# A change to a kernel

A Trainium2 kernel in raw Bass. Each change is traced through the code before it is run; then its result is given, and at the end why.

## The inputs

From the reference program:

~~~python
kernel_name = 'mk_recurrent_d1_jaxref_r8_3ca12a'
~~~

The reference program's inputs, by name, type and shape:

~~~text
L0_attn_x: float32 [8, 512, 128]
L0_attn_ln1_w: float32 [128]
L0_attn_ln1_b: float32 [128]
L0_attn_in_proj_w: float32 [644, 128]
L0_attn_conv_w: float32 [384, 4]
L0_attn_conv_b: float32 [384]
L0_attn_dt_bias: float32 [4]
L0_attn_A_log: float32 [4]
L0_attn_D: float32 [4]
L0_attn_norm_w: float32 [256]
L0_attn_out_proj_w: float32 [128, 256]
L0_attn_ln2_w: float32 [128]
L0_attn_ln2_b: float32 [128]
L0_attn_mlp_w1: float32 [512, 128]
L0_attn_mlp_b1: float32 [512]
L0_attn_mlp_w2: float32 [128, 512]
L0_attn_mlp_b2: float32 [128]
L0_ffn_n1_w: float32 [128]
L0_ffn_n2_w: float32 [128]
L0_ffn_wq: float32 [128, 128]
L0_ffn_wk: float32 [128, 128]
L0_ffn_wv: float32 [128, 128]
L0_ffn_wo: float32 [128, 128]
L0_ffn_qn_w: float32 [8]
L0_ffn_kn_w: float32 [8]
L0_ffn_gate_w: float32 [4, 128]
L0_ffn_e0_up: float32 [256, 128]
L0_ffn_e0_down: float32 [128, 256]
L0_ffn_e1_w1: float32 [256, 128]
L0_ffn_e1_w2: float32 [256, 128]
L0_ffn_e1_down: float32 [128, 256]
L0_ffn_e2_l1: float32 [256, 128]
L0_ffn_e2_l2: float32 [256, 256]
L0_ffn_e2_l3: float32 [256, 256]
L0_ffn_e2_l4: float32 [128, 256]
L0_ffn_e3_down: float32 [128, 128]
L0_ffn_e3_up: float32 [256, 128]
L0_ffn_e3_out: float32 [128, 256]
~~~

## The kernel

This version passes the check below. Parts that the changes do not touch are left out, as marked.

~~~python
from contextlib import ExitStack
import concourse.bass as bass
from concourse import mybir
F32 = mybir.dt.float32
F32R = mybir.dt.float32r
BF16 = mybir.dt.bfloat16
ALU = mybir.AluOpType
ACT = mybir.ActivationFunctionType
AX = mybir.AxisListType
P = 128
B, L, D = 8, 512, 128
T = L // P
NH, HP, NS = 4, 64, 64
DI = NH * HP
CONV = DI + 2 * NS
TAPS = 4
AH, HD = 16, 8
G = 4
# ... lines 19 to 21 left out
EPS = 1e-5
EPS_RMS = 1.1920929e-07
# ... lines 24 to 30 stand in the diff
                  ("gate", E), ("e0u", 256), ("e3a", 128), ("e2a", 256), ("w1", 512),
                  ("e3b", 256), ("e2b", 512), ("e2c", 512), ("e1a", 256), ("e1b", 256),
# ... lines 33 to 42 left out
def build(nc, x, weights, vectors, rows, consts, out):
    with ExitStack() as ctx:
# ... lines 45 to 48 left out
        per, lead, made = {}, {}, []
        def signal(name, per_round, ahead=0):
            sem = ctx.enter_context(nc.semaphore(name))
            per[sem.name], lead[sem.name] = per_round, ahead
            made.append(sem)
            return sem
        def at(sem, r, k):
            return (r + 2 + lead[sem.name]) * per[sem.name] + k
        W = sb("W", [P, W_TOTAL])
        vec = sb("vec", [P, V_TOTAL])
        row = sb("row", [P, R_TOTAL])
# ... lines 60 to 62 left out
        after = cst[:, 2 * P:3 * P]
        ones = cst[:, 3 * P:4 * P]
        future = cst[:, 4 * P:5 * P]
        before = cst[:, 5 * P:5 * P + 16].rearrange("p (e f) -> p e f", e=E)
        identb = sb("identb", [P, P], BF16)
        maskb = sb("maskb", [P, P], BF16)
# ... lines 69 to 92 left out
        qT = sb("qT", [P, G, L], F32R)
        kT = sb("kT", [P, G, L], F32R)
        va = sb("va", [P, T, AH, 32])
        mx = sb("mx", [P, T, G, 4])
        mhl = sb("mhl", [P, G, T, 4, 2])
        mT = sb("mT", [8, 2, L], F32R)
        pr = sb("pr", [P, 4, 2, L])
# ... lines 100 to 113 left out
        dec = sb("dec", [P, 3, T, NH])
        rs = sb("rs", [P, 2, NH, P])
        es = sb("es", [P, 2, NH, P])
        gm = sb("gm", [P, 2, P])
        wm = sb("wm", [P, 2, NH, P])
        xdt = sb("xdt", [P, 2, DI])
        xw = sb("xw", [P, 2, DI])
# ... lines 121 to 124 left out
        yz = sb("yz", [P, 2, DI])
        junk = sb("junk", [P, 2, DI])
        yss = sb("yss", [P, T])
# ... lines 128 to 144 left out
        share = pr[:].rearrange("p a h l -> p (a h) l")
        hm, h0, h2c = share[:, 0:4], share[:, 4:6], share[:, 6:8]
        h2a = rs[:].rearrange("p k h t -> p k (h t)")
        h2b = es[:].rearrange("p k h t -> p k (h t)")
        h1a = wm[:].rearrange("p k h t -> p k (h t)")
        h1 = sb("h1", [P, 2, L])
        h3a = sb("h3a", [P, L])
        h3b = sb("h3b", [P, 2, L])
# ... lines 153 to 158 stand in the diff
        wh_loaded = signal("wh_loaded", 0)
        wt_loaded = signal("wt_loaded", 0)
# ... lines 161 to 163 left out
        m_moved = [signal(f"m_moved{g}", 4 * 16) for g in range(G)]
# ... lines 165 to 168 left out
        pool_passed = signal("pool_passed", 0)
# ... lines 170 to 175 left out
        ot_ps = signal("ot_ps", G - 1)
# ... lines 177 to 183 left out
        qkT_ps = signal("qkT_ps", 2 * G)
        s_ps = signal("s_ps", G * UNITS)
        mT_ps = signal("mT_ps", G)
        e_ps = signal("e_ps", G * UNITS)
        pv_ps = signal("pv_ps", G * UNITS)
        cum_ps = signal("cum_ps", 1)
        seg_ps = signal("seg_ps", T)
        xt_ps = signal("xt_ps", T)
        y_ps = signal("y_ps", T)
        hn_ps = signal("hn_ps", T - 1)
# ... lines 194 to 200 left out
        ry_sb = signal("ry_sb", 2)
# ... lines 202 to 209 left out
        x2ss_sb = signal("x2ss_sb", 1)
# ... lines 211 to 219 left out
        dec_sb = signal("dec_sb", 1)
        seg_sb = signal("seg_sb", T)
        p_sb = signal("p_sb", G * UNITS)
        oT_sb = signal("oT_sb", G)
        yss_sb = signal("yss_sb", T)
# ... lines 225 to 230 left out
        ao_sb = signal("ao_sb", 2 * (G - 1))
# ... lines 232 to 246 left out
        mx_sb = signal("mx_sb", G * UNITS)
# ... lines 248 to 253 left out
        xdt_sb = signal("xdt_sb", T)
        gm_sb = signal("gm_sb", T)
        wm_sb = signal("wm_sb", T)
        yc_sb = signal("yc_sb", 2 * (T - 1))
        yz_sb = signal("yz_sb", T)
# ... lines 259 to 266 left out
        pm_sb = signal("pm_sb", G * UNITS)
        xw_sb = signal("xw_sb", T - 1)
        rn_sb = signal("rn_sb", 8, 1)
# ... lines 270 to 277 stand in the diff
                sp_e.sem_inc(sem, per[sem.name])
            sp_e.dma_start(xin[:], x[0].rearrange("(t p) c -> p t c", p=P)).then_inc(x_loaded, 16)
# ... lines 280 to 284 left out
            sp_e.sem_inc(xres_loaded, 16)
            sp_e.sem_inc(out_stored, 16)
# ... lines 287 to 321 left out
        def _(pe):
            def mm(o, lhsT, rhs, start=True, stop=True):
                return pe.matmul(o, lhsT, rhs, start=start, stop=stop, skip_group_check=True)
# ... lines 325 to 328 left out
            def prep_a(r):
                pe.wait_ge(xab_sb, at(xab_sb, r, 1))
                pe.wait_ge(seg_sb, at(seg_sb, r, T))
                transposes(R[1], lambda t: xa[:, t, :]).then_inc(xaT_ps, 1)
# ... lines 333 to 358 stand in the diff
                if g >= 2:
                    pe.wait_ge(seg_sb, at(seg_sb, r, g))
                for t in range(T):
# ... lines 362 to 392 stand in the diff
                    if g == 0:
# ... lines 394 to 404 stand in the diff
                pe.wait_ge(yz_sb, at(yz_sb, r, g + 1))
                for t in range(T):
                    i = pe.transpose(R[3][:, t * P:(t + 1) * P], oT[:, g % 2, t * P:(t + 1) * P], ident)
                i.then_inc(ot_ps, 1)
            def cumulate(r):
                pe.wait_ge(dt_sb, at(dt_sb, r, 15))
                pe.wait_ge(mx_sb, at(mx_sb, r, 2 * UNITS - 1))
                flat = dta[:].rearrange("p c h -> p (c h)")
                for n, lhs in enumerate((upto, after, ones)):
                    i = mm(S[0][:, 0, 16 * n:16 * n + 16], lhs, flat)
                i.then_inc(cum_ps, 1)
            def segments(r, c):
                pe.wait_ge(rs_sb, at(rs_sb, r, c + 1))
                if c == 0:
                    pe.wait_ge(moe_sb, at(moe_sb, r, 4 * E))
                elif c == 1:
                    pe.wait_ge(h_sb, at(h_sb, r, 1))
                else:
                    pe.wait_ge(h_sb, at(h_sb, r, 2 * c - 1))
                mm(R[1][:, :], after, rs[:, c % 2].rearrange("p h t -> p (h t)")).then_inc(seg_ps, 1)
            def scan_inputs(r, c):
# ... lines 426 to 434 left out
                mm(R[2][:, 3 * P:4 * P], xact[0:NS, 2, s], cT[:, s]).then_inc(xt_ps, 1)
            def scan_outputs(r, c):
                s = slice(c * P, (c + 1) * P)
                pe.wait_ge(wm_sb, at(wm_sb, r, c + 1))
                pe.wait_ge(xdt_sb, at(xdt_sb, r, c + 1))
                if c == 0:
                    pe.wait_ge(moe_sb, at(moe_sb, r, 2 * E))
                else:
                    pe.wait_ge(h_sb, at(h_sb, r, 2 * c - 1))
                    pe.wait_ge(ao_sb, at(ao_sb, r, 2 * c))
# ... lines 445 to 451 left out
            def new_state(r, c):
                pe.wait_ge(xw_sb, at(xw_sb, r, c + 1))
                pe.wait_ge(gm_sb, at(gm_sb, r, c + 1))
                pe.wait_ge(seg_sb, at(seg_sb, r, c + 1))
                if c >= 1:
                    pe.wait_ge(mT_sb, at(mT_sb, r, c + 2))
                mm(R[1][0:NS, 0:DI], btok[:, c % 2, :], xw[:, c % 2, :]).then_inc(hn_ps, 1)
            def turn_y(r, c):
                pe.wait_ge(yz_sb, at(yz_sb, r, c + 1))
                pe.wait_ge(gm_sb, at(gm_sb, r, c + 1))
                for n in range(2):
                    i = pe.transpose(R[2][:, n * P:(n + 1) * P], yz[:, c % 2, n * P:(n + 1) * P], ident)
                i.then_inc(yT_ps, 1)
# ... lines 465 to 519 left out
            def stage_b(r, tail, head):
# ... lines 521 to 570 left out
                if head:
                    for n in range(2 * G):
# ... lines 573 to 576 left out
                        elif n % 2 == 0:
# ... lines 578 to 580 left out
                        transposes(bank(n % 4),
                                   lambda t: tokqk[:, t, n % 2, 4 * (n // 2):4 * (n // 2) + 4, :]
# ... lines 583 to 589 stand in the diff
                m_unit(0)
                if tail:
                    up(r, 4, "e2a", 1, x_in)
                m_unit(1)
                if tail:
                    up(r, 5, "w1", 0, [x1T[:]])
                m_unit(2)
                if tail:
                    up(r, 6, "w1", 1, [x1T[:]])
                m_unit(3)
# ... lines 600 to 604 left out
                m_unit(5)
                if tail:
                    up(r, 9, "e2b", 0, [h2a[:, 0], h2a[:, 1]], 5)
                m_unit(6)
                if tail:
                    up(r, 10, "e2b", 1, [h2a[:, 0], h2a[:, 1]])
                m_unit(7)
                if tail:
                    up(r, 11, "w1", 2, [x1T[:]])
                m_unit(8)
                if tail:
                    up(r, 12, "w1", 3, [x1T[:]])
# ... lines 617 to 645 stand in the diff
                    for t in range(T):
                        for n in range(4):
                            i = mm(R[0][:, t * P:(t + 1) * P], hm[:, n, t * P:(t + 1) * P],
                                   w("w2")[:, n * D:(n + 1) * D], n == 0, n == 3)
                    i.then_inc(mlp_ps, 1)
                if head:
                    ring_free(r, 21)
                    turn_maxima(r, 1, R[1])
                    cumulate(r)
# ... lines 655 to 702 stand in the diff
                pe.sem_inc(sem, per[sem.name])
# ... lines 704 to 719 left out
        def _(act):
# ... lines 721 to 729 left out
            def evac_maxima(r, g, o):
                act.wait_ge(mT_ps, at(mT_ps, r, g + 1))
                if g < 2:
                    act.wait_ge(m_moved[g + 2], at(m_moved[g + 2], r, 0))
                else:
                    act.wait_ge(m_moved[g - 2], at(m_moved[g - 2], r, 64))
                act.activation(mT[:, g % 2, :], o[0:8, :], ACT.Copy).then_inc(mT_sb, 1)
            def evac_values(r, g):
                act.wait_ge(pv_ps, at(pv_ps, r, UNITS * (g + 1)))
                if g == 1:
                    act.wait_ge(ot3_ps, at(ot3_ps, r, 1))
                else:
                    act.wait_ge(ot_ps, at(ot_ps, r, g - 1 if g else 0))
                act.activation(oT[:, g % 2, :], R[0][:, :], ACT.Copy).then_inc(oT_sb, 1)
            def evac_y(r, c):
                act.wait_ge(yT_ps, at(yT_ps, r, c + 1))
                act.wait_ge(op_ps, at(op_ps, r, 1))
                for n in range(2):
                    i = act.activation(yT[:, n, c * P:(c + 1) * P], R[2][:, n * P:(n + 1) * P], ACT.Copy,
                                       scale=vec[:, V_NORM + n:V_NORM + n + 1])
                i.then_inc(yT_sb, 1)
            def evac_a(r):
                act.wait_ge(xaT_ps, at(xaT_ps, r, 1))
                act.wait_ge(z_ps, at(z_ps, r, T))
                act.activation(xaT[:], R[1][:, :], ACT.Identity, bias=vec[:, V_LN1B:V_LN1B + 1],
                               scale=vec[:, V_LN1W:V_LN1W + 1]).then_inc(xaT_sb, 1)
# ... lines 756 to 775 left out
            def stage_b(r, tail, head):
# ... lines 777 to 791 left out
                if tail:
# ... lines 793 to 797 left out
                    for t in range(T):
                        i = act.activation(junk[:, t // 2, t % 2 * D:t % 2 * D + D], x2[:, t, :], ACT.Square,
                                           accum_out=x2ss[:, t:t + 1])
# ... lines 801 to 823 left out
                if head:
# ... lines 825 to 827 left out
                    act.activation(sp[:, 2], sp[:, 1], ACT.Exp, scale=-1.0).then_inc(spe_sb, 1)
                if tail:
                    act.wait_ge(gate_sb, at(gate_sb, r, 6))
                    act.wait_ge(wts_sb, at(wts_sb, r, 0))
                    act.activation(gt[:, 5], gt[:, 4], ACT.Exp).then_inc(gexp_sb, 1)
                if head:
                    act.wait_ge(e_ps, at(e_ps, r, 0))
                    for g in range(G):
                        act.wait_ge(qkT_ps, at(qkT_ps, r, 2 * g + 1))
                        act.activation(qT[:, g, :], bank(2 * g % 4), ACT.Copy).then_inc(qT_sb, 1)
                if tail:
                    act.wait_ge(moe_ps, at(moe_ps, r, 0))
                    act.wait_ge(pv_ps, at(pv_ps, r, 0))
                    act.wait_ge(seg_ps, at(seg_ps, r, 0))
                    act.wait_ge(wm_sb, at(wm_sb, r, 0))
# ... lines 843 to 869 left out
                if head:
                    act.wait_ge(z_sb, at(z_sb, r, T))
# ... lines 872 to 885 stand in the diff
                act.activation(gs[:], x2[:], ACT.Exp, scale=-1.0).then_inc(gs_sb, 1)
            def stage_a(r, tail):
# ... lines 888 to 890 left out
                act.wait_ge(yc_sb, at(yc_sb, r, 0))
# ... lines 892 to 922 stand in the diff
            for sem in act_sems:
                act.sem_inc(sem, per[sem.name])
            for sem in (ry_sb, r2_sb, r3_sb, aoT_sb, x2ss_sb, xfT_sb, x1T_sb, gexp_sb, act_up, gs_sb):
                act.sem_inc(sem, per[sem.name])
# ... lines 927 to 929 left out
            act.activation(neg_a[:], row[:, R_ALOG:R_ALOG + NH], ACT.Exp).then_inc(act_set, 1)
            evac_a(-2)
# ... lines 932 to 939 left out
            negative_exp(B - 1)
        @block.vector
        def _(dve):
# ... lines 943 to 945 left out
            def values(r, g, turned, done):
                view = R[3][:, :].rearrange("p (t j x) -> p t j x", t=T, j=4)
                dve.wait_ge(turned, at(turned, r, g + 1 if g < 3 else 1))
                dve.wait_ge(aoT_ps, at(aoT_ps, r, 1 if g < 3 else 0))
                dve.reciprocal(rden[:], view[:, :, :, HD]).then_inc(done, 1)
                dve.wait_ge(done, at(done, r, 2 * g + 1 if g < 3 else 1))
# ... lines 952 to 963 stand in the diff
                dve.tensor_copy(mhl[:, g, :, :, 0].bitcast(F32R), mx[:, :, g, :]).then_inc(mhl_sb, 1)
                dve.wait_ge(mhl_sb, at(mhl_sb, r, 2 * g + 1))
                tt(mhl[:, g, :, :, 1], mx[:, :, g, :], mhl[:, g, :, :, 0],
                   ALU.subtract).then_inc(mhl_sb, 1)
            def conv_taps(r, n, taps):
                for k in taps:
                    wk = vcol(V_CONVW + TAPS * n + k)
                    if k == TAPS - 1:
                        ts(cv[:, n], xc[:, n, k:k + L], wk, vcol(V_CONVB + n), ALU.mult,
# ... lines 973 to 977 left out
            def stats(r):
                dve.wait_ge(x_loaded, at(x_loaded, r, 16))
                for t in range(T):
                    i = dve.bn_stats(st6[:, t, :], xin[:, t, :])
                i.then_inc(stat_sb, 1)
                dve.wait_ge(stat_sb, at(stat_sb, r, 1))
                dve.sem_inc(dve_passed, 1)
                for t in range(T):
                    i = dve.bn_aggr(mv[:, t, :], st6[:, t, :])
                i.then_inc(stat_sb, 1)
            def norms(r):
                dve.wait_ge(rn_sb, at(rn_sb, r, 8))
                dve.wait_ge(xaT_ps, at(xaT_ps, r, 0))
                dve.wait_ge(xbT_ps, at(xbT_ps, r, 0))
                for t in range(T):
                    ts(xa[:, t, :], xin[:, t, :], mv[:, t, 0:1], lnv[:, 4, t:t + 1], ALU.subtract, ALU.mult)
                for t in range(T):
                    i = ts(xb[:, t, :], xin[:, t, :], mv[:, t, 0:1], lnv[:, 5, t:t + 1],
                           ALU.subtract, ALU.mult)
                i.then_inc(xab_sb, 1)
            def gate_logits(r):
                flat = [gt[:, n].rearrange("p t e -> p (t e)") for n in range(12)]
                dve.wait_ge(gate_ps, at(gate_ps, r, 1))
                dve.tensor_copy(flat[0], R[2][:, 0:T * E]).then_inc(gate_sb, 1)
                dve.wait_ge(gate_sb, at(gate_sb, r, 1))
                tt(flat[1], flat[0], flat[0], ALU.is_equal).then_inc(gate_sb, 1)
                ts(flat[2], flat[0], FMAX, -FMAX, ALU.min, ALU.max).then_inc(gate_sb, 1)
                dve.wait_ge(gate_sb, at(gate_sb, r, 3))
                tt(flat[3], flat[2], flat[1], ALU.mult).then_inc(gate_sb, 1)
# ... lines 1007 to 1071 left out
            def stage_b(r, tail, head):
# ... lines 1073 to 1111 left out
                if head:
# ... lines 1113 to 1118 left out
                    flat = sq[:].rearrange("p t a h d -> p t (a h d)")
                    tt(flat, flat, wqk[:].rearrange("p a h d -> p (a h d)").unsqueeze(1)
                       .broadcast_to([P, T, 2 * D]), ALU.mult).then_inc(nqk_sb, 1)
                    dve.wait_ge(nqk_sb, at(nqk_sb, r, 2))
                    dve.wait_ge(qkT_ps, at(qkT_ps, r, 0))
                    for a in range(2):
                        parts = tokqk[:, :, a, :, 0:2 * HD * (1 + a)]
                        dve.tensor_copy(
                            parts.rearrange("p t h (n d) -> p t h n d", d=HD)[:, :, :, ::1 + a].bitcast(F32R),
                            sq[:, :, a].unsqueeze(3).broadcast_to([P, T, AH, 2, HD])).then_inc(nqk_sb, 1)
# ... lines 1129 to 1132 left out
                if head:
                    dve.wait_ge(z_sb, at(z_sb, r, T))
                    tt(sp[:, 0], zraw[:, :, DI:DI + NH],
                       row[:, R_DTB:R_DTB + NH].unsqueeze(1).broadcast_to([P, T, NH]),
# ... lines 1137 to 1142 left out
                if head:
                    dve.wait_ge(e_ps, at(e_ps, r, 0))
                    for g in range(G):
                        dve.wait_ge(qkT_ps, at(qkT_ps, r, 2 * g + 2))
                        dve.tensor_copy(kT[:, g, :], bank((2 * g + 1) % 4)).then_inc(kT_sb, 1)
# ... lines 1148 to 1154 stand in the diff
                            conv_taps(r, 0, (1, 0))
                        if m == 2:
# ... lines 1157 to 1161 left out
                        if m == UNITS - 1:
                            split_maxima(r, 0)
                        if m == UNITS + 1 and tail:
# ... lines 1165 to 1179 left out
                for t in range(T):
                    if tail:
                        dve.wait_ge(moe_ps, at(moe_ps, r, t + 1))
                        for e in range(E):
# ... lines 1184 to 1186 left out
                                dve.wait_ge(wts_sb, at(wts_sb, r, 13))
                            stt(out=x2[:, t, MASKED:D], in0=R[(22 + t) % 4][:, e * OC:(e + 1) * OC],
# ... lines 1189 to 1195 stand in the diff
                    ts(gs[:], gs[:], 1.0, None, ALU.add).then_inc(gr_sb, 1)
                else:
                    dve.wait_ge(gr_sb, at(gr_sb, r, 1))
                    dve.reciprocal(gs[:, step - 1, :], gs[:, step - 1, :]).then_inc(gr_sb, 1)
            def scan_products(r, c):
                dve.wait_ge(xt_ps, at(xt_ps, r, c + 1))
                dve.wait_ge(y_ps, at(y_ps, r, c - 1))
                dve.wait_ge(xw_sb, at(xw_sb, r, c - 1 if c >= 2 else 0))
                dve.wait_ge(hn_ps, at(hn_ps, r, c - 1 if c >= 2 else 0))
                tt(xdt[:, c % 2, :].rearrange("p (h d) -> p h d", h=NH),
                   R[2][:, 0:DI].rearrange("p (h d) -> p h d", h=NH),
                   dt[:, c, :].unsqueeze(2).broadcast_to([P, NH, HP]), ALU.mult).then_inc(xdt_sb, 1)
                dve.tensor_copy(btok[:, c % 2, :], R[2][:, DI:DI + NS])
                tt(gm[:, c % 2, :], R[2][:, 3 * P:4 * P], upto, ALU.mult).then_inc(gm_sb, 1)
            def scan_weights(r, c):
                dve.wait_ge(seg_sb, at(seg_sb, r, c + 1))
                dve.wait_ge(gm_sb, at(gm_sb, r, c + 1))
                dve.wait_ge(y_ps, at(y_ps, r, c - 1))
                tt(wm[:, c % 2], es[:, c % 2], gm[:, c % 2, :].unsqueeze(1).broadcast_to([P, NH, P]),
                   ALU.mult).then_inc(wm_sb, 1)
            def scan_combine(r, c):
# ... lines 1217 to 1219 left out
                dve.wait_ge(yss_sb, at(yss_sb, r, c - 1))
# ... lines 1221 to 1231 left out
                tt(yz[:, c % 2, :], y, zraw[:, c, 0:DI], ALU.mult).then_inc(yz_sb, 1)
            def scan_state(r, c):
                dve.wait_ge(hn_ps, at(hn_ps, r, c + 1))
                if c == 0:
                    dve.tensor_copy(hst[:], R[1][0:NS, 0:DI]).then_inc(h_sb, 1)
                else:
                    tt(hdec[:].rearrange("p (h d) -> p h d", h=NH),
                       hst[:].rearrange("p (h d) -> p h d", h=NH),
                       dec[0:NS, 2, c, :].unsqueeze(2).broadcast_to([NS, NH, HP]),
# ... lines 1241 to 1243 left out
            def stage_a(r, tail):
                dve.wait_ge(rn_sb, at(rn_sb, r, 0))
                for t in range(T):
# ... lines 1247 to 1274 stand in the diff
                dve.sem_inc(sem, per[sem.name])
            stats(-2)
            dve.wait_ge(c_loaded, 48)
            dve.tensor_copy(identb[:], ident).then_inc(dve_set, 1)
            dve.tensor_copy(maskb[:], future).then_inc(dve_set, 1)
            for n, (col, scale) in enumerate(((R_QN, HD ** -0.5), (R_KN, 1.0))):
                ts(wqk[:, n], row[:, col:col + HD].unsqueeze(1).broadcast_to([P, AH, HD]), scale, None,
# ... lines 1282 to 1297 left out
        def _(pool):
            tt, ts = pool.tensor_tensor, pool.tensor_scalar
            def first_norms(r):
# ... lines 1301 to 1304 left out
                pool.sem_inc(pool_passed, 1)
# ... lines 1306 to 1313 left out
                pool.sem_inc(pool_passed, 1)
# ... lines 1315 to 1322 left out
            def stage_b(r, tail, head):
# ... lines 1324 to 1327 left out
                if head:
                    pool.wait_ge(xc_sb, at(xc_sb, r, 3))
                    pool.wait_ge(conv_sb, at(conv_sb, r, 0))
                    pool.sem_inc(pool_passed, 1)
# ... lines 1332 to 1334 left out
                    for i, k in enumerate((2, 1, 0)):
                        tap = V_CONVW + 4 * n + k
                        if i:
                            pool.wait_ge(conv_pool, at(conv_pool, r, 2 * i + 1))
                            pool.sem_inc(pool_passed, 1)
# ... lines 1340 to 1343 left out
            def decays(r, c, tail):
                pool.wait_ge(dt_sb, at(dt_sb, r, 15))
                if c == 0 and tail:
                    pool.wait_ge(up_ps, at(up_ps, r, 11))
                pool.wait_ge(seg_ps, at(seg_ps, r, c - 1))
                tt(rs[:, c % 2], upto.unsqueeze(1).broadcast_to([P, NH, P]),
                   dta[:, c, :].unsqueeze(2).broadcast_to([P, NH, P]), ALU.mult).then_inc(rs_sb, 1)
            def join(r):
                pool.wait_ge(gr_sb, at(gr_sb, r, 1 + T))
                tt(gs[:], x2[:], gs[:], ALU.mult).then_inc(og_sb, 1)
                pool.wait_ge(sv_sb, at(sv_sb, r, 1))
                pool.wait_ge(og_sb, at(og_sb, r, 1))
                tt(gs[:], x1[:], gs[:], ALU.mult).then_inc(og_sb, 1)
                pool.wait_ge(og_sb, at(og_sb, r, 2))
                pool.wait_ge(xres_loaded, at(xres_loaded, r, 16))
# ... lines 1359 to 1387 stand in the diff
                pool.sem_inc(sem, per[sem.name])
# ... lines 1389 to 1391 left out
            pool.memset(va[:], 0.0).then_inc(pool_set, 1)
# ... lines 1393 to 1395 left out
            pool.memset(va[:, :, :, HD:HD + 1], 1.0).then_inc(pool_set, 1)
# ... lines 1397 to 1406 left out
def kernel(**inputs):
# ... lines 1408 to 1415 left out
    blocks = {
# ... lines 1417 to 1438 left out
    def cols(v, n=1):
# ... lines 1440 to 1446 left out
    at = np.arange(P)
# ... lines 1448 to 1460 left out
~~~

## The check

Each version is built for the chip and then run in the instruction-level simulator with its race detector on. The run must end, and the outputs must be finite and agree with the reference within bounds. A version can fail by a data race, a semaphore race, a deadlock, NaN or inf, wrong values, a read of memory that it has not written, or a refusal by the build. The simulator fills memory that was never written with NaN and refuses most reads of bytes that still belong to an earlier tile. The race detector takes semaphore waits and drains, with what follows from them, as order. Queue order serves between TensorE's matmuls and transposes, except in the row-tile case below; on another engine it does not order a compute instruction's write after an earlier compute instruction's read, whatever the distance. It also counts as data races, when nothing orders them, two engines on one PSUM bank and 32-partition quadrant, reads included; two matmuls from different row tiles of one tiling mode into one bank and quadrant; and two Pool instructions in which different Q7 cores both read or both write the same 16 partitions, the cores being counted from each operand's start partition. A wait on an engine's compute instruction covers its earlier compute instructions. Most reads of SBUF or PSUM bytes last written under another tensor's name are refused, padding included.

## Change 1, to the kernel above

~~~diff
--- before.py
+++ after.py
@@ -24,7 +24,12 @@
 FMAX = 3.4028234663852886e38
 NEG = -1e30
 EXP_LN = "natural_log_exp_and_others"
-UNITS = 8
+UNIT = ((512, 512, (0, 1)), (512, 512, (2, 3)), (384, 512, (0, 1)), (384, 512, (2, 3)),
+        (256, 256, (0, 1, 2, 3)), (128, 128, (0, 1, 2, 3)))
+UNITS = len(UNIT)
+MAX_AT = {0: 12, 1: 13, 2: 14, 3: 15, 4: 16, 5: 17, 7: 18, 8: 19, 9: 20, 11: 21, 12: 22, 13: 23}
+LAST_MAX = max(MAX_AT)
+SIGMOID_AT = (5, 6, 8, 10, 12)
 W_COLS = {}
 _at = 0
 for _name, _n in (("qkv", 3 * D), ("x", CONV), ("zdt", DI + NH), ("wo", OC), ("op", 2 * D),
@@ -153,6 +158,8 @@
         gs = sb("gs", [P, T, D])
         S = [ps(f"S{i}", [P, 2, L]) for i in range(2)]
         R = [ps(f"R{i}", [P, L]) for i in range(4)]
+        S_flat = [p[:].rearrange("p b n -> p (b n)") for p in S]
+        pr_flat = [pr[:, i].rearrange("p b n -> p (b n)") for i in range(4)]
         def bank(i):
             return S[i // 2][:, i % 2, :]
         c_loaded = signal("c_loaded", 0)
@@ -270,8 +277,11 @@
         og_sb = signal("og_sb", 3)
         pool_sems = made[:]
         block = ctx.enter_context(nc.Block())
-        def unit(u):
-            return u // 2, u % 2
+        def score_pair(e):
+            return e % 2 if e > LAST_MAX + 2 else 1
+        def blocks(flat, u, n=None):
+            cols, stride, heads = UNIT[u]
+            return flat.rearrange("p (h n) -> p h n", n=stride)[:, 0:len(heads), 0:n or cols]
         @block.sync
         def _(sp_e):
             for sem in (x_loaded, xres_loaded, c_moved, *m_moved, out_stored):
@@ -333,26 +343,29 @@
             def prep_b(r):
                 pe.wait_ge(xaT_sb, at(xaT_sb, r, 1))
                 transposes(R[1], lambda t: xb[:, t, :]).then_inc(xbT_ps, 1)
-            def max_scores(r, g, u):
-                i, pair = unit(u)
-                m = UNITS * g + u
-                which = u % 2 if g < 2 else 0
-                if m == 0 or m == 1:
+            def max_scores(r, m):
+                g, u = m // UNITS, m % UNITS
+                n, stride, heads = UNIT[u]
+                i = n // P - 1
+                pair = m % 2 if g < 2 else 0
+                if m < 2:
                     pe.wait_ge(qT_sb, at(qT_sb, r, G))
                     pe.wait_ge(kT_sb, at(kT_sb, r, G))
                 elif g < 2:
                     pe.wait_ge(mx_sb, at(mx_sb, r, m - 1))
+                elif m == 2 * UNITS:
+                    pe.wait_ge(dec_sb, at(dec_sb, r, 1))
                 else:
-                    pe.wait_ge(mx_sb, at(mx_sb, r, m - 1 if m == 2 * UNITS else m))
-                    if m == 2 * UNITS:
-                        pe.wait_ge(dec_sb, at(dec_sb, r, 1))
-                n = P * (i + 1)
-                for h in range(2):
-                    j = 32 * (2 * pair + h)
-                    mm(S[which][:, h, 0:n], qT[j:j + 32, g, i * P:(i + 1) * P], kT[j:j + 32, g, 0:n],
-                       True, False)
-                for h in range(2):
-                    o = mm(S[which][:, h, i * P:(i + 1) * P], identb[:], maskb[:], False, True)
+                    pe.wait_ge(mx_sb, at(mx_sb, r, m))
+                per_bank = L // stride
+                for b in range(len(heads) // per_bank):
+                    out = S[pair][:, b, :].rearrange("p (h n) -> p h n", n=stride)
+                    mm(out[:, :, i * P:(i + 1) * P], identb[:],
+                       maskb[:].unsqueeze(1).broadcast_to([P, per_bank, P]), True, False)
+                    for h in range(per_bank):
+                        j = 32 * heads[b * per_bank + h]
+                        o = mm(out[:, h, 0:n], qT[j:j + 32, g, i * P:(i + 1) * P], kT[j:j + 32, g, 0:n],
+                               False, True)
                 o.then_inc(s_ps, 1)
             def turn_maxima(r, g, o):
                 pe.wait_ge(mhl_sb, at(mhl_sb, r, 2 * g + 2))
@@ -362,31 +375,28 @@
                     i = pe.transpose(o[0:8, t * P:(t + 1) * P],
                                      mhl[:, g, t].rearrange("p j x -> p (j x)"), ident)
                 i.then_inc(mT_ps, 1)
-            def exp_scores(r, g, u):
-                i, pair = unit(u)
-                e = UNITS * g + u
-                which = 1 if g < 2 else u % 2
+            def exp_scores(r, e):
+                g, u = e // UNITS, e % UNITS
+                n, stride, heads = UNIT[u]
                 if e == 0:
                     pe.wait_ge(mx_sb, at(mx_sb, r, 2 * UNITS))
-                elif g < 2:
+                elif score_pair(e) == 1 == score_pair(e - 1):
                     pe.wait_ge(p_sb, at(p_sb, r, e))
-                elif e == 2 * UNITS:
+                elif score_pair(e - 2) == 1 and score_pair(e) == 0:
                     pe.wait_ge(mx_sb, at(mx_sb, r, 4 * UNITS))
-                elif e == 2 * UNITS + 1:
-                    pe.wait_ge(p_sb, at(p_sb, r, e - 1))
                 else:
                     pe.wait_ge(p_sb, at(p_sb, r, e - 1))
                 if u == 0:
                     pe.wait_ge(m_moved[g], at(m_moved[g], r, 64))
-                n = L - P * i
-                for h in range(2):
-                    j = 32 * (2 * pair + h)
-                    o = mm(S[which][:, h, 0:n], kT[j:j + 32, g, i * P:(i + 1) * P],
-                           qT[j:j + 32, g, i * P:L])
+                out = blocks(S_flat[score_pair(e)], u)
+                for h, head in enumerate(heads):
+                    j = 32 * head
+                    o = mm(out[:, h, :], kT[j:j + 32, g, L - n:L - n + P], qT[j:j + 32, g, L - n:L])
                 o.then_inc(e_ps, 1)
-            def weigh_values(r, g, u):
-                i, pair = unit(u)
-                e = UNITS * g + u
+            def weigh_values(r, e):
+                g, u = e // UNITS, e % UNITS
+                n, stride, heads = UNIT[u]
+                i = T - n // P
                 pe.wait_ge(pm_sb, at(pm_sb, r, e + 1))
                 pe.wait_ge(p_sb, at(p_sb, r, e + 1))
                 if u == 0:
@@ -394,11 +404,10 @@
                         pe.wait_ge(moe_sb, at(moe_sb, r, 3 * E))
                     else:
                         pe.wait_ge(oT_sb, at(oT_sb, r, g))
-                n = L - P * i
-                for h in range(2):
-                    j = 2 * pair + h
-                    o = mm(R[0][32 * j:32 * j + 32, i * P:L], va[:, i, 4 * g + j, :],
-                           pr[:, e % 4, h, 0:n], i == 0, i == T - 1)
+                p = blocks(pr_flat[e % 4], u)
+                for h, j in enumerate(heads):
+                    o = mm(R[0][32 * j:32 * j + 32, i * P:L], va[:, i, 4 * g + j, :], p[:, h, :],
+                           i == 0, i == T - 1)
                 o.then_inc(pv_ps, 1)
             def turn_values(r, g):
                 pe.wait_ge(oT_sb, at(oT_sb, r, g + 1))
@@ -583,7 +592,7 @@
                                    .rearrange("p j x -> p (j x)")).then_inc(qkT_ps, 1)
                 def m_unit(m):
                     if head:
-                        max_scores(r, m // UNITS, m % UNITS)
+                        max_scores(r, m)
                 x_in = [xfT[:]]
                 if tail:
                     up(r, 3, "e2a", 0, x_in)
@@ -617,29 +626,25 @@
                 m_unit(9)
                 if tail:
                     up(r, 13, "e2c", 0, [h2b[:, 0], h2b[:, 1]], 11)
-                m_unit(10)
                 if tail:
                     up(r, 14, "e2c", 1, [h2b[:, 0], h2b[:, 1]])
-                m_unit(11)
                 if head:
                     ring_free(r, 15)
                     turn_maxima(r, 0, R[3])
                 if tail:
                     up(r, 16, "e1a", 0, x_in)
-                m_unit(12)
+                m_unit(10)
                 if tail:
                     up(r, 17, "e1a", 1, x_in)
-                m_unit(13)
+                m_unit(11)
                 if tail:
                     up(r, 18, "e1b", 0, x_in)
-                m_unit(14)
                 if tail:
                     if head:
                         ring_free(r, 19)
                     else:
                         pe.wait_ge(act_up, at(act_up, r, 12))
                     mm(R[19 % 4][:, :], w("e1b")[:, P:2 * P], xfT[:]).then_inc(up_ps, 1)
-                m_unit(15)
                 if tail:
                     ring_free(r, 20)
                     pe.wait_ge(act_up, at(act_up, r, 13))
@@ -655,48 +660,45 @@
                 if tail:
                     experts_down(r, 0, head)
                 if head:
-                    exp_scores(r, 0, 0)
-                    max_scores(r, 2, 0)
+                    exp_scores(r, 0)
+                    max_scores(r, MAX_AT[0])
                 if tail:
                     experts_down(r, 1, head)
                 if head:
-                    exp_scores(r, 0, 1)
-                    max_scores(r, 2, 1)
+                    exp_scores(r, 1)
+                    max_scores(r, MAX_AT[1])
                 if tail:
                     experts_down(r, 2, head)
                     experts_down(r, 3, head)
             def stage_a(r):
-                for g in range(G):
-                    for u in range(UNITS):
-                        e = UNITS * g + u
-                        if e == 0:
-                            scan_inputs(r, 0)
-                            segments(r, 0)
-                        if e > 1:
-                            exp_scores(r, g, u)
-                            if g < 2:
-                                max_scores(r, g + 2, u)
-                        if e > 0:
-                            weigh_values(r, (e - 1) // UNITS, (e - 1) % UNITS)
-                        if u == 0 and g > 0:
-                            segments(r, g)
-                            scan_inputs(r, g)
-                        if u == 2:
-                            if g in (1, 2):
-                                turn_maxima(r, g + 1, R[1])
-                            if g >= 1:
-                                turn_values(r, g - 1)
-                        if u == 3:
-                            scan_outputs(r, g)
-                        if u == 4 and g < T - 1:
-                            new_state(r, g)
-                        if u == 7:
-                            turn_y(r, g)
-                        if g == 3 and u == 4:
-                            prep_a(r)
-                        if g == 3 and u == 6:
-                            prep_b(r)
-                weigh_values(r, G - 1, UNITS - 1)
+                scan_inputs(r, 0)
+                segments(r, 0)
+                for e in range(G * UNITS):
+                    g, u = e // UNITS, e % UNITS
+                    if e > 1:
+                        exp_scores(r, e)
+                        if e in MAX_AT:
+                            max_scores(r, MAX_AT[e])
+                    if e > 0:
+                        weigh_values(r, e - 1)
+                    if u == 0 and g > 0:
+                        segments(r, g)
+                        scan_inputs(r, g)
+                    if u == 2 and g >= 1:
+                        turn_values(r, g - 1)
+                    if (g, u) in ((1, 2), (2, 3)):
+                        turn_maxima(r, g + 1, R[1])
+                    if u == 3:
+                        scan_outputs(r, g)
+                    if u == 4 and g < T - 1:
+                        new_state(r, g)
+                    if u == UNITS - 1:
+                        turn_y(r, g)
+                    if (g, u) == (3, 3):
+                        prep_a(r)
+                    if (g, u) == (3, 5):
+                        prep_b(r)
+                weigh_values(r, G * UNITS - 1)
             for sem in pe_sems:
                 pe.sem_inc(sem, per[sem.name])
             for sem in (op_ps, ot3_ps, aoT_ps, wo_ps, xfT_ps, x1T_ps, gate_ps, up_ps, mlp_ps, moe_ps):
@@ -872,14 +874,11 @@
                     act.wait_ge(spa_sb, at(spa_sb, r, 1))
                     act.activation(zs, zs, ACT.Silu).then_inc(zs_sb, 1)
                     evac_maxima(r, 1, R[1])
-            def exponentiate(r, g, u):
-                i, _ = unit(u)
-                e = UNITS * g + u
-                which = 1 if g < 2 else u % 2
+            def exponentiate(r, e):
                 act.wait_ge(e_ps, at(e_ps, r, e + 1))
                 act.wait_ge(pv_ps, at(pv_ps, r, e - 3))
-                n = L - P * i
-                act.activation(pr[:, e % 4, :, 0:n], S[which][:, :, 0:n], ACT.Exp).then_inc(p_sb, 1)
+                act.activation(blocks(pr_flat[e % 4], e % UNITS), blocks(S_flat[score_pair(e)], e % UNITS),
+                               ACT.Exp).then_inc(p_sb, 1)
             def negative_exp(r):
                 act.wait_ge(moe_sb, at(moe_sb, r, T * E))
                 act.wait_ge(og_sb, at(og_sb, r, 0))
@@ -892,31 +891,31 @@
                 act.wait_ge(xw_sb, at(xw_sb, r, 0))
                 act.activation(dec[:].rearrange("p a c h -> p (a c h)"), S[0][:, 0, 0:48],
                                ACT.Exp).then_inc(dec_sb, 1)
-                for g in range(G):
-                    for u in range(UNITS):
-                        exponentiate(r, g, u)
-                        if u == 0:
-                            if g > 0:
-                                evac_values(r, g - 1)
-                                evac_y(r, g - 1)
-                        if u == (1 if g == 0 else 0):
-                            act.wait_ge(seg_ps, at(seg_ps, r, g + 1))
-                            act.wait_ge(wm_sb, at(wm_sb, r, g - 1))
-                            act.activation(es[:, g % 2].rearrange("p h t -> p (h t)"), R[1][:, :],
-                                           ACT.Exp).then_inc(seg_sb, 1)
-                        if u == 2 and g in (1, 2):
-                            evac_maxima(r, g + 1, R[1])
-                        if u == 5:
-                            act.wait_ge(yz_sb, at(yz_sb, r, g + 1))
-                            act.wait_ge(ry_sb, at(ry_sb, r, 1))
-                            act.wait_ge(yss_sb, at(yss_sb, r, g - 1))
-                            act.wait_ge(x2ss_sb, at(x2ss_sb, r, 1))
-                            act.activation(junk[:, g % 2, :], yz[:, g % 2, :], ACT.Square,
-                                           accum_out=yss[:, g:g + 1]).then_inc(yss_sb, 1)
-                        if u == 3 and g == 0 and tail:
-                            negative_exp(r)
-                        if u == 5 and g == 3:
-                            evac_a(r)
+                for e in range(G * UNITS):
+                    g, u = e // UNITS, e % UNITS
+                    exponentiate(r, e)
+                    if u == 0:
+                        if g > 0:
+                            evac_values(r, g - 1)
+                            evac_y(r, g - 1)
+                    if u == (1 if g == 0 else 0):
+                        act.wait_ge(seg_ps, at(seg_ps, r, g + 1))
+                        act.wait_ge(wm_sb, at(wm_sb, r, g - 1))
+                        act.activation(es[:, g % 2].rearrange("p h t -> p (h t)"), R[1][:, :],
+                                       ACT.Exp).then_inc(seg_sb, 1)
+                    if (g, u) in ((1, 2), (2, 3)):
+                        evac_maxima(r, g + 1, R[1])
+                    if u == 5:
+                        act.wait_ge(yz_sb, at(yz_sb, r, g + 1))
+                        act.wait_ge(ry_sb, at(ry_sb, r, 1))
+                        act.wait_ge(yss_sb, at(yss_sb, r, g - 1))
+                        act.wait_ge(x2ss_sb, at(x2ss_sb, r, 1))
+                        act.activation(junk[:, g % 2, :], yz[:, g % 2, :], ACT.Square,
+                                       accum_out=yss[:, g:g + 1]).then_inc(yss_sb, 1)
+                    if e == 3 and tail:
+                        negative_exp(r)
+                    if (g, u) == (3, 4):
+                        evac_a(r)
                 evac_y(r, T - 1)
                 evac_b(r)
                 evac_values(r, G - 1)
@@ -952,12 +951,13 @@
                 tt(ao[:, :, 32 * g:32 * g + 32].rearrange("p t (j d) -> p t j d", j=4),
                    view[:, :, :, 0:HD], rden[:].unsqueeze(3).broadcast_to([P, T, 4, HD]),
                    ALU.mult).then_inc(done, 1)
-            def maxima(r, g, u):
-                i, pair = unit(u)
-                which = u % 2 if g < 2 else 0
-                dve.wait_ge(s_ps, at(s_ps, r, UNITS * g + u + 1))
-                dve.tensor_reduce(mx[:, i, g, 2 * pair:2 * pair + 2], S[which][:, :, 0:P * (i + 1)],
-                                  AX.X, ALU.max, negate=True).then_inc(mx_sb, 1)
+            def maxima(r, m):
+                g, u = m // UNITS, m % UNITS
+                n, _, heads = UNIT[u]
+                dve.wait_ge(s_ps, at(s_ps, r, m + 1))
+                dve.tensor_reduce(mx[:, n // P - 1, g, heads[0]:heads[-1] + 1],
+                                  blocks(S_flat[m % 2 if g < 2 else 0], u), AX.X, ALU.max,
+                                  negate=True).then_inc(mx_sb, 1)
             def split_maxima(r, g):
                 dve.wait_ge(mx_sb, at(mx_sb, r, UNITS * (g + 1)))
                 dve.wait_ge(mT_ps, at(mT_ps, r, g + 1 - G))
@@ -1148,7 +1148,7 @@
                     dve.wait_ge(xc_sb, at(xc_sb, r, 3))
                     dve.wait_ge(conv_sb, at(conv_sb, r, 0))
                     for m in range(2 * UNITS):
-                        maxima(r, m // UNITS, m % UNITS)
+                        maxima(r, m)
                         if m == 0:
                             conv_taps(r, 0, (3, 2))
                         if m == 1:
@@ -1189,7 +1189,7 @@
                                 scalar=wts[:, t, e:e + 1], in1=x2[:, t, MASKED:D],
                                 op0=ALU.mult, op1=ALU.add).then_inc(moe_sb, 1)
                     if head and t < 2:
-                        maxima(r, 2, t)
+                        maxima(r, MAX_AT[t])
             def sigmoid(r, step):
                 if step == 0:
                     dve.wait_ge(gs_sb, at(gs_sb, r, 1))
@@ -1247,28 +1247,28 @@
                     i = ts(xn[:, t, :], xin[:, t, :], mv[:, t, 0:1], lnv[:, 1, t:t + 1],
                            ALU.subtract, ALU.mult)
                 i.then_inc(xn_sb, 1)
-                for g in range(G):
-                    for u in range(UNITS):
-                        if 0 < g < 2 or g == 0 and u >= 2:
-                            maxima(r, g + 2, u)
-                        if u == (1 if g == 0 else 0):
-                            scan_products(r, g)
-                        if u == (2 if g == 0 else 1):
-                            scan_weights(r, g)
-                        if tail and (g, u) in ((0, 6), (0, 7), (1, 1), (1, 4), (1, 7)):
-                            sigmoid(r, ((0, 6), (0, 7), (1, 1), (1, 4), (1, 7)).index((g, u)))
-                        if u == 2 and g >= 1:
-                            values(r, g - 1, ot_ps, ao_sb)
-                        if u == 4:
-                            scan_combine(r, g)
-                        if u == 5 and g < T - 1:
-                            scan_state(r, g)
-                        if u == 6 and g == 1:
-                            stats(r)
-                        if u == 5 and g == 2:
-                            norms(r)
-                    if g < 2:
-                        split_maxima(r, g + 2)
+                for e in range(G * UNITS):
+                    g, u = e // UNITS, e % UNITS
+                    if e in MAX_AT and e > 1:
+                        maxima(r, MAX_AT[e])
+                        if MAX_AT[e] % UNITS == UNITS - 1:
+                            split_maxima(r, MAX_AT[e] // UNITS)
+                    if u == (1 if g == 0 else 0):
+                        scan_products(r, g)
+                    if u == (2 if g == 0 else 1):
+                        scan_weights(r, g)
+                    if u == 2 and g >= 1:
+                        values(r, g - 1, ot_ps, ao_sb)
+                    if u == 4:
+                        scan_combine(r, g)
+                    if u == 5 and g < T - 1:
+                        scan_state(r, g)
+                    if e in SIGMOID_AT and tail:
+                        sigmoid(r, SIGMOID_AT.index(e))
+                    if (g, u) == (1, 5):
+                        stats(r)
+                    if (g, u) == (2, 4):
+                        norms(r)
             for sem in dve_sems:
                 dve.sem_inc(sem, per[sem.name])
             for sem in (ao3_sb, x1_sb, ln2_sb, x2_sb, xf_sb, x1n_sb, gate_sb, wts_sb, h1_sb, sv_sb, moe_sb, gr_sb):
@@ -1359,29 +1359,28 @@
                 tt(xres[:], gs[:], xres[:], ALU.add).then_inc(og_sb, 1)
             def stage_a(r, tail):
                 decays(r, 0, tail)
-                for g in range(G):
-                    for u in range(UNITS):
-                        e = UNITS * g + u
-                        pool.wait_ge(p_sb, at(p_sb, r, e + 1))
-                        pool.sem_inc(pool_passed, 1)
-                        keep = pr[:, e % 4, :, 0:P]
-                        pool.affine_select(out=keep, in_=keep, compare_op=ALU.is_ge, fill=0.0, base=0,
-                                           pattern=[[0, 2], [1, P]], channel_multiplier=-1)\
-                            .then_inc(pm_sb, 1)
-                        if u == 1 and g < T - 1:
-                            pool.wait_ge(xdt_sb, at(xdt_sb, r, g + 1))
-                            pool.wait_ge(dec_sb, at(dec_sb, r, 1))
-                            pool.wait_ge(hn_ps, at(hn_ps, r, g - 1 if g >= 2 else 0))
-                            tt(xw[:, g % 2, :].rearrange("p (h d) -> p h d", h=NH),
-                               xdt[:, g % 2, :].rearrange("p (h d) -> p h d", h=NH),
-                               dec[:, 1, g, :].unsqueeze(2).broadcast_to([P, NH, HP]),
-                               ALU.mult).then_inc(xw_sb, 1)
-                        if u == 4 and g < T - 1:
-                            decays(r, g + 1, tail)
-                        if u == 0 and g == 2 and tail:
-                            join(r)
-                        if u == 1 and g == 2:
-                            first_norms(r)
+                for e in range(G * UNITS):
+                    g, u = e // UNITS, e % UNITS
+                    pool.wait_ge(p_sb, at(p_sb, r, e + 1))
+                    pool.sem_inc(pool_passed, 1)
+                    keep = blocks(pr_flat[e % 4], u, P)
+                    pool.affine_select(out=keep, in_=keep, compare_op=ALU.is_ge, fill=0.0, base=0,
+                                       pattern=[[0, len(UNIT[u][2])], [1, P]], channel_multiplier=-1)\
+                        .then_inc(pm_sb, 1)
+                    if u == 1 and g < T - 1:
+                        pool.wait_ge(xdt_sb, at(xdt_sb, r, g + 1))
+                        pool.wait_ge(dec_sb, at(dec_sb, r, 1))
+                        pool.wait_ge(hn_ps, at(hn_ps, r, g - 1 if g >= 2 else 0))
+                        tt(xw[:, g % 2, :].rearrange("p (h d) -> p h d", h=NH),
+                           xdt[:, g % 2, :].rearrange("p (h d) -> p h d", h=NH),
+                           dec[:, 1, g, :].unsqueeze(2).broadcast_to([P, NH, HP]),
+                           ALU.mult).then_inc(xw_sb, 1)
+                    if u == 3 and g < T - 1:
+                        decays(r, g + 1, tail)
+                    if u == 0 and g == 2 and tail:
+                        join(r)
+                    if u == 1 and g == 2:
+                        first_norms(r)
             for sem in pool_sems:
                 pool.sem_inc(sem, per[sem.name])
             for sem in (x1b_sb, og_sb):
~~~

### Trace

1. Hunks in order.
- Constants: `UNITS` goes from 8 to 6. `UNIT`, `MAX_AT`, `LAST_MAX` = 13 and `SIGMOID_AT` are new. Semaphores sized `G * UNITS` now count 24 a round.
- `S_flat`, `pr_flat`: flat 1024-column views of `S[i]` and `pr[:, i]`.
- `score_pair`, `blocks`: choice of S pair and per-head views at stride 512, 256 or 128.
- `max_scores`: the mask matmul comes first with start, the score matmuls follow without start, `per_bank` heads share a bank, and one `mx_sb` wait is dropped.
- `exp_scores`: new wait ladder, output through `blocks`, all heads of the unit.
- `weigh_values`: reads `blocks(pr_flat[e % 4], u)`, writes `R[0]`.
- PE `stage_b`: `m_unit` 0 to 11 only, calls by flat index.
- PE `stage_a`: flat loop; `turn_maxima`, `turn_y`, `prep_a`, `prep_b` move.
- ACT: `exponentiate` through `blocks`; `evac_maxima` and `evac_a` move.
- DVE: `maxima` through `blocks`; `split_maxima`, `sigmoid`, `stats`, `norms` move.
- Pool: `affine_select` over 2 or 4 heads; `decays` moves to u == 3.

2. Shapes of `blocks`. Units 0 to 3 have stride 512: view [P, 2, 512], cut to 384 columns for units 2 and 3, with head h in bank h of the pair. Unit 4 has stride 256: [P, 4, 256], with columns 0, 256, 512, 768, so heads 0 and 1 lie in bank 0 and heads 2 and 3 in bank 1. Unit 5 has stride 128: [P, 8, 128] cut to 4 heads, columns 0 to 511, so all four lie in bank 0. Every output stays inside one 2 KiB bank.

3. Coverage. In `max_scores`, `i = n // P - 1` gives 3, 3, 2, 2, 1, 0, so each query tile gets heads 0 to 3 in `mx`. In `weigh_values`, `i = T - n // P` gives 0, 0, 1, 1, 2, 3. Start falls on i == 0, over columns 0:512 for each quadrant 32j. Keys `L - n:L - n + P` equal `i * P:(i + 1) * P`. The indices match the old arithmetic.

4. Does mask-first accumulation give score plus mask? The Trainium skill, page "PSUM — Partial Sum Buffer", states that a first matmul clears the written-bits of the whole bank on the quadrants it writes, and that a later one adds where the bit is set and overwrites where it is clear. Unit 0: the mask sets columns 384:512, and the score matmul overwrites 0:384 and adds on 384:512. Unit 4, bank 0: the mask sets 128:256 and 384:512, head 0 covers 0:256 and head 1 covers 256:512. One start per bank leaves the sums right. In `exp_scores` every matmul has start and stop and only clears bits, so earlier heads keep their data.

5. Do two row tiles meet in one bank? The score matmul is `mm(out[:, h, 0:n], qT[j:j + 32, g, ...], kT[j:j + 32, g, 0:n], False, True)` with `j = 32 * heads[b * per_bank + h]`. Both operands have 32 partitions starting at j. The Trainium skill, page "TensorE: Matmul & The Clock Gate", states that the operands' start partition fixes the row tile, and that K=32 matmuls in distinct row groups run concurrently. The old code sent j = 0 and j = 32 to `S[which][:, 0]` and `S[which][:, 1]`, which are separate banks. The same holds for new units 0 to 3, where `per_bank` = 1.

6. Unit 4, m = 4, g = 0, pair 0. `per_bank = 512 // 256` = 2. For b = 0, h = 0 has j = 0 and h = 1 has j = 32. Both write `S[0][:, 0, :]`, on 128 output partitions (the stationary operand has 128 columns), so they share all four quadrants. They are issued back to back. The only wait, `pe.wait_ge(mx_sb, at(mx_sb, r, m - 1))`, stands before the loop, and the only increment, `o.then_inc(s_ps, 1)`, after it. No wait or drain separates them. For b = 1, j = 64 and j = 96 share bank 1 in the same manner.

7. The check excludes row tiles from TensorE queue order and counts two matmuls from different row tiles of one tiling mode into one bank and quadrant as a data race. Both matmuls are 32-row, 128-column tiles, so the mode is the same. The mask matmul precedes both and does not stand between them. Disjoint columns do not help, since the rule goes by bank and quadrant. The Trainium skill, page "PSUM — Partial Sum Buffer", reports the collision error for this pairing at four or more fp32 columns. This is a data race on every schedule. It is reached at unit 4 of the first `stage_b` with `head`; that call sits in the left-out lines between `m_unit(3)` and `m_unit(5)`, and `m_unit(5)` is printed.

8. Unit 5, m = 5, pair 1: `per_bank` = 4, so j = 0, 32, 64, 96 all write `S[1][:, 0, :]` consecutively. `exp_scores` repeats the pattern at e = 4 (`out[:, 0]`, `out[:, 1]` in bank 0 of `S[1]`) and at e = 5 (four heads, one bank). The fault recurs in every group.

9. Could something fail before m = 4? For m = 0, 1 the waits on `qT_sb` and `kT_sb` at G cover the evacuations of `bank(0..3)`. For m = 2, `mx_sb` at 1 means `maxima(r, 0)` has read `S[0]`; for m = 3, count 2 covers `S[1]`. The previous occupant of each bank is therefore ordered by a semaphore. DVE `maxima(r, m)` waits on `s_ps` at m + 1, which comes from PE alone. These trips hold.

10. The build. The new moving operand `maskb[:].unsqueeze(1).broadcast_to([P, per_bank, P])` is bf16 in SBUF with a zero step on a later dimension. The output is fp32 PSUM, at most 512 columns, and the partition comes from dimension 0. The Trainium skill does not say whether a zero-step moving operand is accepted, so a refusal stays a small risk. No buffer grows.

11. The dropped wait at m = 12. It overwrites `S[0]`, last read by `maxima(r, 10)`, which is `mx_sb` count 11. `cumulate` waits `mx_sb` at `2 * UNITS - 1` = 11, and `exp_scores(r, 0)`, issued just before, waits for 12. `dec_sb` at 1 covers the ACT read of `S[0][:, 0, 0:48]`. The access is ordered.

12. The `exp_scores` ladder. `score_pair` is 1 up to e = 15, then 0, 1, 0 and so on. For e = 1 to 15 the wait is `p_sb` at e. At e = 16 it is `mx_sb` at 24, after `maxima(r, 23)`. At e = 17 it is `p_sb` at 16, covering exp 15 on `S[1]`. At e = 18 it is `p_sb` at 17, covering exp 16 on `S[0]`. At e = 23 it is 22. Each count names the last reader.

13. Cycles. `turn_maxima(r, 2, ...)` at e = 8 needs `split_maxima(r, 2)`, done at DVE e = 5 after m = 17, and `m_moved[2]` is needed at e = 12. `turn_maxima(r, 3, ...)` at e = 15 needs m = 23 from e = 13, and `m_moved[3]` is needed at e = 18. `segments(r, g + 1)` needs `decays` at Pool u == 3, which is earlier. `join` at Pool e = 12 needs `gr_sb` at 5 from DVE e = 12, which waits on PE e = 12 and on earlier steps. `prep_a` at e = 21 needs `seg_sb` at T from ACT e = 18. No cycle shows. Some waits guarding `R[1]` around `prep_a`, `prep_b` and `evac_b` are left out.

14. Weighing. The row-tile conflict in `max_scores` at unit 4 is certain on every schedule and comes in the first round, before any `stage_a` instruction. A build refusal of the broadcast operand would come earlier but has no printed support. The forecast is a data race on the PSUM bank `S[0][:, 0, :]`.

Verdict before the run: it fails with a data race (chance of passing: 6 in 100).

### Result

The version failed with a data race.

~~~text
PsumBankConflict: PSUM bank conflict (core 0): PE WRITE(S0) and the earlier PE WRITE(S0) both use PSUM bank 0, partitions 0-31, and nothing orders them: the earlier instruction is PE instruction #69 and engine PE is only synchronized with PE instructions through #63. PSUM collision: two Tensor Engine matmuls from different row tiles (stationary operands at SBUF partitions 0 and 32, tiling mode 32x128) write the same PSUM bank quadrant (partitions 0-127 and 0-127) without ordering. The PE array runs different row tiles of one tiling mode concurrently; on trn2 this is NRT error 1004 (PSUM_COLLISION) at 4 or more fp32 columns per matmul and silently wrong sums at 1-2 columns.
Prior Instruction I-332 :  PE Matmult out=[dt.float32@S0_set:[[1024, 128], [1, 256]]] in=[dt.float32r@sb_kT_set:[[2048, 32], [1, 256]], dt.float32r@sb_qT_set+128:[[2048, 32], [1, 128]]] start_tensor_calc=False stop_tensor_calc=True tile_size=(32, 128) tile_position=(0, 0) 
Current Instruction I-333 :  PE Matmult out=[dt.float32@S0_set+256:[[1024, 128], [1, 256]]] in=[dt.float32r@sb_kT_set+65536:[[2048, 32], [1, 256]], dt.float32r@sb_qT_set+65664:[[2048, 32], [1, 128]]] start_tensor_calc=False stop_tensor_calc=True tile_size=(32, 128) tile_position=(32, 0) 
  F
~~~

## Trying a fix

Steps 5 to 8 of the trace already found this fault. I-332 and I-333 are heads 0 and 1 of unit 4: stationary partitions 0 and 32, both in bank 0 of `S0`, byte 256 columns apart in elements, unordered past PE #63. Each bank needs one row tile; `exp_scores` repeats the slip, so both layouts change.

~~~diff
--- before.py
+++ after.py
@@ -25,6 +25,6 @@
 NEG = -1e30
 EXP_LN = "natural_log_exp_and_others"
-UNIT = ((512, 512, (0, 1)), (512, 512, (2, 3)), (384, 512, (0, 1)), (384, 512, (2, 3)),
-        (256, 256, (0, 1, 2, 3)), (128, 128, (0, 1, 2, 3)))
+UNIT = (((512,), (0, 1)), ((512,), (2, 3)), ((384,), (0, 1)), ((384,), (2, 3)),
+        ((256, 128), (0, 1)), ((256, 128), (2, 3)))
 UNITS = len(UNIT)
 MAX_AT = {0: 12, 1: 13, 2: 14, 3: 15, 4: 16, 5: 17, 7: 18, 8: 19, 9: 20, 11: 21, 12: 22, 13: 23}
@@ -159,5 +159,4 @@
         S = [ps(f"S{i}", [P, 2, L]) for i in range(2)]
         R = [ps(f"R{i}", [P, L]) for i in range(4)]
-        S_flat = [p[:].rearrange("p b n -> p (b n)") for p in S]
         pr_flat = [pr[:, i].rearrange("p b n -> p (b n)") for i in range(4)]
         def bank(i):
@@ -280,7 +279,8 @@
         def score_pair(e):
             return e % 2 if e > LAST_MAX + 2 else 1
-        def blocks(flat, u, n=None):
-            cols, stride, heads = UNIT[u]
-            return flat.rearrange("p (h n) -> p h n", n=stride)[:, 0:len(heads), 0:n or cols]
+        def parts(u):
+            widths, heads = UNIT[u]
+            return [(b, 32 * head, sum(widths[:k]), n)
+                    for b, head in enumerate(heads) for k, n in enumerate(widths)]
         @block.sync
         def _(sp_e):
@@ -346,6 +346,5 @@
             def max_scores(r, m):
                 g, u = m // UNITS, m % UNITS
-                n, stride, heads = UNIT[u]
-                i = n // P - 1
+                widths, heads = UNIT[u]
                 pair = m % 2 if g < 2 else 0
                 if m < 2:
@@ -358,13 +357,11 @@
                 else:
                     pe.wait_ge(mx_sb, at(mx_sb, r, m))
-                per_bank = L // stride
-                for b in range(len(heads) // per_bank):
-                    out = S[pair][:, b, :].rearrange("p (h n) -> p h n", n=stride)
-                    mm(out[:, :, i * P:(i + 1) * P], identb[:],
-                       maskb[:].unsqueeze(1).broadcast_to([P, per_bank, P]), True, False)
-                    for h in range(per_bank):
-                        j = 32 * heads[b * per_bank + h]
-                        o = mm(out[:, h, 0:n], qT[j:j + 32, g, i * P:(i + 1) * P], kT[j:j + 32, g, 0:n],
-                               False, True)
+                for b in range(len(heads)):
+                    diag = S[pair][:, b, widths[0] - P:sum(widths)].rearrange("p (k n) -> p k n", n=P)
+                    mm(diag, identb[:],
+                       maskb[:].unsqueeze(1).broadcast_to([P, len(widths), P]), True, False)
+                for b, j, col, n in parts(u):
+                    o = mm(S[pair][:, b, col:col + n], qT[j:j + 32, g, n - P:n], kT[j:j + 32, g, 0:n],
+                           False, True)
                 o.then_inc(s_ps, 1)
             def turn_maxima(r, g, o):
@@ -378,5 +375,4 @@
             def exp_scores(r, e):
                 g, u = e // UNITS, e % UNITS
-                n, stride, heads = UNIT[u]
                 if e == 0:
                     pe.wait_ge(mx_sb, at(mx_sb, r, 2 * UNITS))
@@ -389,13 +385,10 @@
                 if u == 0:
                     pe.wait_ge(m_moved[g], at(m_moved[g], r, 64))
-                out = blocks(S_flat[score_pair(e)], u)
-                for h, head in enumerate(heads):
-                    j = 32 * head
-                    o = mm(out[:, h, :], kT[j:j + 32, g, L - n:L - n + P], qT[j:j + 32, g, L - n:L])
+                for b, j, col, n in parts(u):
+                    o = mm(S[score_pair(e)][:, b, col:col + n], kT[j:j + 32, g, L - n:L - n + P],
+                           qT[j:j + 32, g, L - n:L])
                 o.then_inc(e_ps, 1)
             def weigh_values(r, e):
                 g, u = e // UNITS, e % UNITS
-                n, stride, heads = UNIT[u]
-                i = T - n // P
                 pe.wait_ge(pm_sb, at(pm_sb, r, e + 1))
                 pe.wait_ge(p_sb, at(p_sb, r, e + 1))
@@ -405,8 +398,8 @@
                     else:
                         pe.wait_ge(oT_sb, at(oT_sb, r, g))
-                p = blocks(pr_flat[e % 4], u)
-                for h, j in enumerate(heads):
-                    o = mm(R[0][32 * j:32 * j + 32, i * P:L], va[:, i, 4 * g + j, :], p[:, h, :],
-                           i == 0, i == T - 1)
+                for b, j, col, n in parts(u):
+                    i = T - n // P
+                    o = mm(R[0][j:j + 32, i * P:L], va[:, i, 4 * g + j // 32, :],
+                           pr[:, e % 4, b, col:col + n], i == 0, i == T - 1)
                 o.then_inc(pv_ps, 1)
             def turn_values(r, g):
@@ -878,5 +871,6 @@
                 act.wait_ge(e_ps, at(e_ps, r, e + 1))
                 act.wait_ge(pv_ps, at(pv_ps, r, e - 3))
-                act.activation(blocks(pr_flat[e % 4], e % UNITS), blocks(S_flat[score_pair(e)], e % UNITS),
+                n = sum(UNIT[e % UNITS][0])
+                act.activation(pr[:, e % 4, :, 0:n], S[score_pair(e)][:, :, 0:n],
                                ACT.Exp).then_inc(p_sb, 1)
             def negative_exp(r):
@@ -954,9 +948,12 @@
             def maxima(r, m):
                 g, u = m // UNITS, m % UNITS
-                n, _, heads = UNIT[u]
+                widths, heads = UNIT[u]
+                pair = m % 2 if g < 2 else 0
                 dve.wait_ge(s_ps, at(s_ps, r, m + 1))
-                dve.tensor_reduce(mx[:, n // P - 1, g, heads[0]:heads[-1] + 1],
-                                  blocks(S_flat[m % 2 if g < 2 else 0], u), AX.X, ALU.max,
-                                  negate=True).then_inc(mx_sb, 1)
+                for k, n in enumerate(widths):
+                    col = sum(widths[:k])
+                    i = dve.tensor_reduce(mx[:, n // P - 1, g, heads[0]:heads[-1] + 1],
+                                          S[pair][:, :, col:col + n], AX.X, ALU.max, negate=True)
+                i.then_inc(mx_sb, 1)
             def split_maxima(r, g):
                 dve.wait_ge(mx_sb, at(mx_sb, r, UNITS * (g + 1)))
@@ -1364,7 +1361,8 @@
                     pool.wait_ge(p_sb, at(p_sb, r, e + 1))
                     pool.sem_inc(pool_passed, 1)
-                    keep = blocks(pr_flat[e % 4], u, P)
+                    k = len(UNIT[u][0])
+                    keep = pr_flat[e % 4].rearrange("p (h n) -> p h n", n=L // k)[:, :, 0:P]
                     pool.affine_select(out=keep, in_=keep, compare_op=ALU.is_ge, fill=0.0, base=0,
-                                       pattern=[[0, len(UNIT[u][2])], [1, P]], channel_multiplier=-1)\
+                                       pattern=[[0, 2 * k], [1, P]], channel_multiplier=-1)\
                         .then_inc(pm_sb, 1)
                     if u == 1 and g < T - 1:
~~~

Units 4 and 5 now give each bank one head, with widths 256 and 128 side by side, so no bank mixes row tiles. Six units a group and every semaphore count stay. The mask covers columns 128:384, and `affine_select` takes blocks at 0, 256, 512 and 768. The new risks are a wrong offset and the second reduction. The larger risk is a wait in left-out lines that the moved calls no longer meet, hidden so far by the early stop. Chance of passing: 70 in 100.

The patched version passed the check.

The run confirms that one head per bank ends the conflict reported in `max_scores`, and that `exp_scores`, which the failing run had not reached, passes with the same layout; the patched version was not run on a chip. "Each bank needs one row tile" is too strong: a wait between the row tiles would also serve. In the message `+256` counts elements, so "byte" is wrong. The patch cures the fault. It gives up the four-head units and one reduction per unit: units 4 and 5 take two each.

## Why change 1 failed

Two matmuls from different row tiles of one tiling mode may not write one bank and quadrant without order. The rule is the check's, and the Trainium skill, page "PSUM — Partial Sum Buffer", agrees; at this width the chip raises error 1004 too. Before the change each head of a unit had its own bank, so neighbouring row tiles never met, and `mx_sb` or `p_sb` waits ordered reuse by the next unit on the same banks.

The trace in hindsight. The forecast was right, and steps 6 and 7 decided it. Step 8's further cases, unit 5 and `exp_scores`, were not run in the failing version; the patched version removes them as well. The doubt of step 10 is settled for the build: the broadcast `maskb` operand was accepted and stands in the patched version, which settles nothing about the chip. Step 7 placed the `m_unit(4)` call in left-out lines, and the message fits that. Step 13 left the waits around `R[1]` open; the patched version keeps that schedule and passed.

To carry over. When a change packs more row-tiled matmuls into one PSUM bank, list for each bank and quadrant the tiling mode and the start partition of the operands of each matmul that writes it. Two different row tiles of one tiling mode on the same bank and quadrant need order between them, by a semaphore wait that covers the earlier matmul's completion or by a drain, even at disjoint columns; otherwise lay the outputs out so that such row tiles do not share a bank and quadrant.
